# A change to a kernel

A Trainium2 kernel in Tile for eight cores. Each change is traced through the code before it is run; then its result is given, and at the end why.

## The inputs

From the reference program:

~~~python
kernel_name = 'mk_conv_seq_d4_conv_nchw16_498f11'
~~~

The reference program's inputs, by name, type and shape, before any split over the cores:

~~~text
x: bfloat16 [4, 16, 512, 512]
L0_conv_pos_w: bfloat16 [16, 1, 3, 3]
L0_conv_pos_b: bfloat16 [16]
L0_conv_alpha1: bfloat16 [1, 1, 16]
L0_conv_beta1: bfloat16 [1, 1, 16]
L0_conv_color1: bfloat16 [16, 16]
L0_conv_qkv_w: bfloat16 [48, 16]
L0_conv_qkv_b: bfloat16 [48]
L0_conv_proj_w: bfloat16 [16, 16]
L0_conv_proj_b: bfloat16 [16]
L0_conv_alpha2: bfloat16 [1, 1, 16]
L0_conv_beta2: bfloat16 [1, 1, 16]
L0_conv_color2: bfloat16 [16, 16]
L0_conv_fc1_w: bfloat16 [64, 16]
L0_conv_fc1_b: bfloat16 [64]
L0_conv_fc2_w: bfloat16 [16, 64]
L0_conv_fc2_b: bfloat16 [16]
L1_conv_weight: bfloat16 [16, 16, 3, 3]
L1_conv_gamma: bfloat16 [16]
L1_conv_beta: bfloat16 [16]
L2_conv_w1: bfloat16 [16, 16, 3, 3]
L2_conv_b1: bfloat16 [16]
L2_conv_w2: bfloat16 [16, 16, 3, 3]
L2_conv_b2: bfloat16 [16]
L3_conv_conv_w: bfloat16 [16, 16, 3, 3]
L3_conv_w1: bfloat16 [128, 16]
L3_conv_b1: bfloat16 [128]
L3_conv_w2: bfloat16 [16, 128]
L3_conv_b2: bfloat16 [16]
~~~

## The kernel

This version passes the check below. Parts that the changes do not touch are left out, as marked.

~~~python
import numpy as np
import concourse.bass as bass
import concourse.replica_groups as rg
from concourse import mybir
from concourse.libnrt import PhysicalAddress
F = mybir.ActivationFunctionType
A = mybir.AluOpType
bf = mybir.dt.bfloat16
f32 = mybir.dt.float32
# ... lines 10 to 16 stand in the diff
def const_tables():
    p = np.arange(128)
    j, c = p // 16, p % 16
    q = np.arange(128)
    jq, cq = q // 16, q % 16
    cols = {}
    cols["I"] = (p[:, None] == q[None]) * 1.0
    cols["MJ"] = (j[:, None] == jq[None]) * 1.0
    for h in range(2):
        cols[f"MV{h}"] = (j[:, None] == jq[None]) * (cq[None] // 8 == h)
    cols["AVG"] = (c[:, None] == cq[None]) / 64.0
    cols["MP"] = (j[:, None] % 2 == np.arange(2)[None]) * 1.0
    cols["HP"] = (p[:, None] // 64 == np.arange(2)[None]) * 1.0
    cols["KM"] = np.stack([(j % 2 == pp) * (c // 8 == h) for pp in range(2) for h in range(2)], 1)
    e = np.zeros((128, 48))
# ... lines 32 to 34 left out
    cols["E48"] = e
    cols["R16"] = (p[:, None] == cq[None]) * 1.0
    cols["R64"] = (p[:, None] == (q % 64)[None]) * 1.0
    cols["ONE"] = np.ones((128, 128))
    dr = p[:, None] // 16 - q[None] // 16
# ... lines 40 to 45 stand in the diff
    off, arrs, o = {}, [], 0
    for k, v in cols.items():
        off[k] = (o, v.shape[1])
        o += v.shape[1]
        arrs.append(np.asarray(v, np.float32))
    flags = np.zeros((8, 128, 4), np.float32)
    for r in range(8):
        half = r % 2
        tb = (p // 16) % 2
        flags[r, :, 0] = np.where(tb == 0, half, 1)
        flags[r, :, 1] = np.where(tb == 1, 1 - half, 1)
# ... lines 57 to 60 left out
def kernel(tc, ins, outs):
    nc = tc.nc
    V, S, T, G = nc.vector, nc.scalar, nc.tensor, nc.gpsimd
    out = outs[0]
    pid = nc.partition_id()
    half = pid % 2
# ... lines 67 to 70 left out
    ins = {k: v[:] for k, v in ins.items()}
    out = out[:]
    x = ins["x"]
    def dram(ap):
        return ap
# ... lines 76 to 81 stand in the diff
        nc.gpsimd.dma_start(out=FL[:], in_=flagd[:][bass.ds(pid, 1)].rearrange("o p f -> (o p) f"))
        Cb = cp.tile([128, tab.shape[1]], bf, name="Cb")
        def cst(k, dt=bf, rows=128):
            o, n = off[k]
            return (Cb if dt == bf else C32)[0:rows, o:o + n]
        lhT = cp.tile([128, 4, 3, 128], bf, name="lhT")
        lhH = cp.tile([96, 4, 128], bf, name="lhH")
        lqT = cp.tile([128, 3, 128], f16, name="lqT")
        lqH = cp.tile([96, 128], f16, name="lqH")
        wq = cp.tile([128, 128], bf, name="wq")
        wk = cp.tile([128, 128], bf, name="wk")
        wv = cp.tile([128, 2, 128], bf, name="wv")
# ... lines 94 to 104 left out
        KM = cst("KM", f32)
        E48 = cst("E48")
        def conv(pst, LT, LH, X, w, H, hw):
            for dx in range(3):
                T.matmul(pst, LT[:, dx, :], X[:, w, dx:dx + 512], start=dx == 0, stop=False)
            T.matmul(pst, LH, H[:, hw, :], start=False, stop=True)
        def halo(eng, H, X, w0, n, ring):
            def put(h0, o, r0, p0, m, dx):
                while m > 0:
                    k = min(m, ring - r0 % ring)
                    eng.dma_start(out=H[h0:h0 + 16, o:o + k, :], in_=X[p0:p0 + 16, r0 % ring:r0 % ring + k, dx:dx + 512])
                    o, r0, m = o + k, r0 + k, m - k
            for dx in range(3):
                a = max(w0, 1)
                if a < w0 + n:
                    put(32 * dx, a - w0, a - 1, 112, w0 + n - a, dx)
                b = min(w0 + n, 32)
                if b > w0:
# ... lines 123 to 141 stand in the diff
                return psM.tile([128, 512], f32, name="pm")
            Vt = [sc.tile([128, 8, 4, 48], bf, name=f"Vt{i}") for i in range(3)]
            for t in Vt:
# ... lines 145 to 155 stand in the diff
                G.memset(H[:, 0:n, 0:1], 0.0)
                G.memset(H[:, 0:n, 511:512], 0.0)
                def rows(r0, m):
                    return bass.ds(half * 248 + r0, m, step=8) if m > 1 else bass.ds(half * 248 + r0, 1)
                for r in range(8):
                    nc.sync.dma_start(out=X[16 * r:16 * r + 16, 0:n, 1:513], in_=x[0, :, rows(8 * w0 + r, n), :])
                for tb in range(2):
                    for dx in range(3):
                        h0 = 32 * dx + 16 * tb
                        dlo, dhi = max(0, 1 - dx), min(512, 513 - dx)
                        cs = slice(dlo + dx - 1, dhi + dx - 1)
                        wa = 0
                        if tb == 0 and k == 0:
                            nc.sync.dma_start(out=H[h0:h0 + 16, 0:1, dlo:dhi], in_=x[0, :, bass.ds(half * 247, 1), cs])
                            wa = 1
                        if tb == 1 and k == 4:
                            nc.sync.dma_start(out=H[h0:h0 + 16, 0:1, dlo:dhi], in_=x[0, :, bass.ds(half * 247 + 264, 1), cs])
# ... lines 173 to 178 stand in the diff
            def convw(k, w):
                X, H = XS[k]
                pm = pmt()
                conv(pm[:], lhT[:, 0], lhH[:, 0], X, w, H, w)
                V.scalar_tensor_tensor(x1As[k][:, w, :], pm[:], wr10[:, 9:10], X[:, w, 1:513], A.add, A.add)
            def to_b(k):
                a_move(k, x1d[k], x1As[k], True)
                fw = 512 if k < 4 else 64
                x1B = sp.tile([128, 4096], bf, name="x1B")
                b_move(k, x1d[k], x1B[:, 0:8 * fw], False)
                x1Bs[k] = x1B[:, 0:8 * fw].rearrange("p (r x) -> p r x", r=8)
            def reorder(k, hf):
# ... lines 191 to 198 left out
            def grp(b, i, k, hf, gi):
                o = Grp()
                o.b, o.i, o.k, o.hf, o.gi = b, i, k, hf, gi
                o.P = {}
                return o
            def xg(o):
                return x1ws[o.k, o.hf][:, 8 * o.gi:8 * o.gi + 8, :]
            def kmm(o):
                pm = pmt()
                T.matmul(pm[:], wk[:], xg(o).rearrange("p w m -> p (w m)"), start=True, stop=True)
                o.ks = sp.tile([128, 512], bf, name="ks")
                V.tensor_copy(o.ks[:], pm[:])
            def qmm(o):
                pm = pmt()
# ... lines 213 to 225 stand in the diff
                    o.vt = Vt[vcount[0] % 3]
                    vcount[0] += 1
                pm = pmt()
                for wi in range(4):
                    for h in range(2):
                        T.matmul(pm[64 * h:64 * h + 64, 128 * wi:128 * wi + 128], xg(o)[:, 4 * wb + wi, :], wv[:, h, :], start=True, stop=True)
                V.tensor_copy(o.vt[:, 4 * wb:4 * wb + 4, :, :].rearrange("p w t (z c) -> p w t z c", c=16)[:, :, :, 0:3:2, :],
                              pm[:].rearrange("p (w t z c) -> p w t z c", w=4, t=4, z=2))
# ... lines 234 to 245 left out
            def dd(o):
                o.pd = psO.tile([128, 512], f32, name="pd")
                for q in range(2):
                    for t in range(4):
                        T.matmul(o.pd[32 * t:32 * t + 32, :], E48[:, 16 * q:16 * q + 32], o.P[2 * (t // 2) + q][:, t % 2, :], start=q == 0, stop=q == 1)
            def pv(o):
                o.po = psO.tile([128, 512], f32, name="po")
                for w in range(8):
                    for q in range(2):
                        for t in range(4):
                            T.matmul(o.po[32 * t:32 * t + 32, 64 * w:64 * w + 64], o.vt[:, w, t, 16 * q:16 * q + 32],
                                     o.P[2 * (t // 2) + q][:, t % 2, 64 * w:64 * w + 64], start=q == 0, stop=q == 1)
            def lnr(o):
                o.l = sp.tile([128, 512], f32, name="ld_")
                S.activation(o.l[:], o.pd[:], F.Ln)
# ... lines 261 to 268 stand in the diff
            def proj(o):
                pm = pmt()
                T.matmul(pm[:], wp[:], o.o[:], start=True, stop=True)
                V.scalar_tensor_tensor(x2s[o.b][:, o.i, :], pm[:], bcol(1), xg(o).rearrange("p w m -> p (w m)"), A.add, A.add)
            def fc1(o):
                x2g = x2s[o.b][:, o.i, :]
                o.h1 = sp.tile([128, 4, 512], bf, name="h1")
                for tp in range(2):
                    un = psS.tile([128, 2, 512], f32, name="un")
                    for ti in range(2):
                        t = 2 * tp + ti
                        T.matmul(un[:, ti, :], wf1[32 * t:32 * t + 32].rearrange("p a b -> p (a b)"), x2g[32 * t:32 * t + 32, :], start=True, stop=True)
                    S.activation(o.h1[:, 2 * tp:2 * tp + 2, :], un[:], F.Gelu, bias=b1f[:, 0:1])
            def fc2(o):
                pf = psO.tile([128, 512], f32, name="po" if o.i % 2 else "pd")
                for t in range(4):
                    T.matmul(pf[32 * t:32 * t + 32, :], wf2[:].rearrange("p a b -> p (a b)"), o.h1[:, t, :], start=True, stop=True)
                vw = sp.tile([128, 512], bf, name="vw")
                V.scalar_tensor_tensor(vw[:], pf[:], bcol(2), x2s[o.b][:, o.i, :], A.add, A.add)
                V.tensor_reduce(mxs[:, o.n:o.n + 1], vw[:], AX, A.max, apply_absolute_value=True)
                k = o.k
                fw = 512 if k < 4 else 64
                if k not in vBs:
                    vBs[k] = sp.tile([128, 4096], bf, name="vB")
# ... lines 293 to 309 stand in the diff
                    o.P[u] = sp.tile([128, 2, 512], bf, name="Pt", bufs=6)
                for t in range(4):
                    un = psS.tile([128, 2, 512], f32, name="un")
                    for q in range(2):
                        for w in range(8):
                            T.matmul(un[64 * (w % 2):64 * (w % 2) + 64, q, 128 * (w // 2):128 * (w // 2) + 128], o.qs[32 * t:32 * t + 32, 64 * w:64 * w + 64],
                                     o.kz[32 * t:32 * t + 32, q, w].rearrange("p h m -> p (h m)"), start=True, stop=True)
                    u3 = un[:].rearrange("p q (a m) -> p (q a) m", m=64)
                    mx = sc.tile([128, 3, 16], f32, name="mx")
                    V.tensor_reduce(mx[:, 0, :], u3, AX, A.max)
                    e = sp.tile([128, 16, 64], f32, name="e", tag="h1")
                    V.tensor_tensor(e[:], u3, mx[:, 0, :].unsqueeze(2).to_broadcast([128, 16, 64]), A.subtract)
                    S.activation(e[:], e[:], F.Exp)
                    V.tensor_reduce(mx[:, 1, :], e[:], AX, A.add)
                    V.reciprocal(mx[:, 2, :], mx[:, 1, :])
                    pn = sp.tile([128, 2, 512], bf, name="Pt", bufs=6)
                    V.tensor_tensor(pn[:].rearrange("p q (a m) -> p (q a) m", m=64), e[:], mx[:, 2, :].unsqueeze(2).to_broadcast([128, 16, 64]), A.mult)
                    for q in range(2):
                        pm = pmt()
                        for wq in range(4):
# ... lines 330 to 338 stand in the diff
                                fw = 512 if o.k < 4 else 64
                                x1B = sp.tile([128, 4096], bf, name="x1B")
                                b_move(o.k, x1d[o.k], x1B[:, 0:8 * fw], False)
                                x1Bs[o.k] = x1B[:, 0:8 * fw].rearrange("p (r x) -> p r x", r=8)
                            reorder(o.k, o.hf)
                        qk(o)
                        vv(o, 0)
                        vv(o, 1)
                        safe(o)
                        pv(o)
# ... lines 349 to 356 stand in the diff
            flat = [o for bt in groups for o in bt]
            for i, o in enumerate(flat):
                o.n = i
            nsb = tc.no_sync_barrier
            wp_cm = tc.sbuf_pool(name="wprep", bufs=1)
            wp_ = wp_cm.__enter__()
            loads(0)
            def ld(name, shape, src, eng=nc.scalar):
                t = wp_.tile(shape, bf, name=name)
                eng.dma_start(out=t[:], in_=src[:])
                return t
# ... lines 368 to 375 stand in the diff
            for i, k in enumerate(CW):
                n = 9 if i == 0 else 144
                nc.scalar.dma_start(out=Wn[:, i, 0:n], in_=ins[k].rearrange("o i a b -> o (i a b)"))
# ... lines 379 to 425 left out
            def transpose(src, n, m, nm):
                p = ps([m, n])
                T.matmul(p, src[:], cst("I", bf, n)[:, 0:n], start=True, stop=True)
                tb = wp_.tile([m, n], bf, name=nm + "b")
# ... lines 430 to 506 left out
            def late_weights():
                wf = wp_.tile([16, 144], f32, name="wf")
                V.tensor_copy(wf[:], Wn[:, 4, :])
                wm = wp_.tile([16, 1], f32, name="wm")
# ... lines 511 to 548 left out
            def late_weights2():
                for cv in range(1, 5):
                    p = ps([128, 512])
                    for dx in range(3):
                        T.matmul(p[:, dx * 128:dx * 128 + 128], TT[:, cv, dx, :], cst("I"), start=True, stop=True)
                    T.matmul(p[0:96, 384:512], TH[:, cv, :], cst("I"), start=True, stop=True)
                    dT, dH = (lhT[:, cv], lhH[:, cv]) if cv < 4 else (lqT[:], lqH[:])
# ... lines 556 to 559 left out
                convw(1, w)
            to_b(1)
            loads(2)
# ... lines 563 to 569 stand in the diff
            def steps(o, prev, pp, nxt, nx2):
                scores(o, 0)
                nsb()
                while deferred:
                    deferred.pop(0)()
                    nsb()
# ... lines 576 to 581 stand in the diff
                    pv(prev)
                    nsb()
                if nxt:
                    vv(nxt, 0)
# ... lines 586 to 600 left out
                if pp:
                    proj(pp)
# ... lines 603 to 607 left out
            for b in range(4):
                x2s[b] = sp.tile([128, 9, 512], bf, name="x2c", bufs=1)
                G_ = groups[b]
                nsb()
                S.preload_act_table_set("natural_log_exp_and_others")
# ... lines 613 to 619 stand in the diff
                        reorder(b + 1, 0)
                    if i == 5 and b == 3:
                        reorder(4, 0)
                    steps(o, at(i - 1), at(i - 2), at(i + 1), at(i + 2))
                cv = b + 2
                ncv = CH[cv][1] if cv < 5 else 0
                z, y = G_[-1], G_[-2]
# ... lines 627 to 630 left out
                norm(y)
                nsb()
                pv(z)
# ... lines 634 to 655 stand in the diff
                        nsb()
                    if last:
                        fc2(last)
# ... lines 659 to 666 stand in the diff
                    last = o
                deferred.append(lambda o=last: fc2(o))
                if ncv >= L:
                    deferred.append(lambda cv=cv, w=ncv - 1: convw(cv, w))
                if ncv:
# ... lines 672 to 674 left out
                            loads(cv + 1)
                    deferred.append(fin)
                if b == 3:
# ... lines 678 to 731 stand in the diff
            sel = sl.tile([128, 2], f32, name="sel")
            V.tensor_scalar(sel[:], ag[:, 0, :], FL[:, 2:3], None, A.mult)
            V.scalar_tensor_tensor(sel[:], ag[:, 1, :], FL[:, 3:4], sel[:], A.mult, A.add)
            me = cp.tile([128, 2], f32, name="me")
            V.tensor_tensor(me[:, 0:1], sel[:, 0:1], Kc[:], A.add)
            V.scalar_tensor_tensor(me[:, 1:2], me[:, 0:1], me[:, 0:1], sel[:, 1:2], A.mult, A.add)
            meall = cp.tile([128, 8, 2], f32, name="meall")
            with tc.collective(replica_groups=GROUP, shared_outs=[meall[:]], sems=1) as cc:
                (recv,) = cc.sems
                cc.remote_dma_broadcast_einops(meall[:], me[:], remote_sem=recv, repeat="R p f -> S p R f")
                cc.wait_inc(recv, 16, acquire=[meall[:]])
            sm = sl.tile([128, 2], f32, name="sm")
            V.tensor_reduce(sm[:], meall[:].rearrange("p r f -> p f r"), AX, A.add)
            p = pl.tile([128, 512], f32, name="p")
            T.matmul(p[:, 0:2], cst("AVG", f32), sm[:], start=True, stop=True)
            g = sl.tile([128, 8], f32, name="g")
            V.tensor_copy(g[:, 0:2], p[:, 0:2])
            V.scalar_tensor_tensor(g[:, 2:3], g[:, 0:1], g[:, 0:1], g[:, 1:2], A.mult, A.subtract)
            V.scalar_tensor_tensor(g[:, 3:4], alpha[:], 1.0 / 127.0, wstep[:], A.mult, A.mult)
            V.scalar_tensor_tensor(g[:, 4:5], g[:, 3:4], g[:, 3:4], g[:, 2:3], A.mult, A.mult)
            V.tensor_scalar(g[:, 4:5], g[:, 4:5], -1.0, 0.0, A.mult, A.max)
            V.tensor_scalar(g[:, 4:5], g[:, 4:5], 1e-5, None, A.add)
            S.activation(g[:, 5:6], g[:, 4:5], F.Sqrt)
            V.reciprocal(g[:, 6:7], g[:, 5:6])
# ... lines 756 to 775 stand in the diff
                if w0 == 0:
# ... lines 777 to 793 stand in the diff
                p = pc.tile([128, 512], f32, name="pcv")
                conv(p[:], lhT[:, 2], lhH[:, 2], hm, w % RW, Hh, w - h0)
                V.scalar_tensor_tensor(x2[:, w % RW, 1:513], p[:], bcol(6), xL[:, w, 1:513], A.add, A.add)
            Y, PO, HH = {}, {}, {}
            def c3(w):
                Hh, h0 = HT[3, w]
                p = pc.tile([128, 512], f32, name="pcv")
                conv(p[:], lhT[:, 3], lhH[:, 3], x2, w % RW, Hh, w - h0)
                Y[w] = s2.tile([128, 512], bf, name="y3")
                S.copy(Y[w][:], p[:])
            def w1(w, q):
                uns = [pu.tile([128, 2, 512], f32, name="un2") for _ in range(2)]
# ... lines 806 to 812 stand in the diff
                        V.tensor_scalar(h[:], uns[tp][:], b31[:, 0:1], 0.0, A.add, A.max)
                    HH[w, q, tp] = h
            def w2(w):
                PO[w] = pw.tile([128, 512], f32, name="po2")
                for qq in range(2):
# ... lines 818 to 879 stand in the diff
                nsb()
# ... lines 881 to 894 stand in the diff
                        if wx >= 4 and wx % 4 == 0:
                            prep(st, X, wx - 4)
# ... lines 897 to 905 stand in the diff
~~~

## The check

Each version is built for the chip and then run in the instruction-level simulator with its race detector on. The run must end, and the outputs must be finite and agree with the reference within bounds. A version can fail by a data race, a semaphore race, a deadlock, NaN or inf, wrong values, a read of memory that it has not written, or a refusal by the build. The simulator fills memory that was never written with NaN and refuses most reads of bytes that still belong to an earlier tile. Tile gives a tile its slot at its first write; tiles of one tag take their slots in the order in which the code first writes them, while other ready work may be reordered; a deadlock over slots is found when the kernel is built.

## Change 1, to the kernel above

~~~diff
--- before.py
+++ after.py
@@ -10,7 +10,7 @@
 f16 = mybir.dt.float16
 AX = mybir.AxisListType.X
 GROUP = [list(range(8))]
-GUARD = 6000.0
+GUARD = 1850.0
 CH = [(0, 8), (8, 8), (16, 8), (24, 8), (32, 1)]
 def input_shard_spec():
     return {"x": (("core_a", "core_b"), None, None, None)}
@@ -40,6 +40,7 @@
     big = {}
     for dy in range(3):
         big[f"M{dy}"] = (dr == dy - 1) * (c[:, None] == cq[None])
+    cols["TB"] = np.stack([(p // 16) % 2 == 0, (p // 16) % 2 == 1], 1)
     hx, ht = p // 32, (p // 16) % 2
     big["HM"] = (c[:, None] == cq[None]) * np.where(ht[:, None] == 0, q[None] // 16 == 0, q[None] // 16 == 7) * (p[:, None] < 96)
     cols["SEL"] = (np.arange(9)[None] == (2 * ht * 3 + hx)[:, None]) * (p[:, None] < 96)
@@ -76,6 +77,13 @@
     with tc.sbuf_pool(name="const", bufs=1) as cp, tc.tile_pool(name="dr", bufs=1, space=bass.MemoryType.DRAM) as dp:
         x1d = [dp.tile([8, 16, 8, 512], bf, name=f"x1d{i}") for i in range(4)] + [dp.tile([8, 16, 8, 64], bf, name="x1d4")]
         vd = [dp.tile([8, 16, 8, 512], bf, name=f"vd{i}") for i in range(4)] + [dp.tile([8, 16, 8, 64], bf, name="vd4")]
+        mall = cp.tile([128, 8, 1], f32, name="mall")
+        alpha = cp.tile([128, 1], f32, name="alpha")
+        inv = cp.tile([128, 1], f32, name="inv")
+        scl = cp.tile([128, 2], f32, name="scl")
+        m1 = cp.tile([128, 1], f32, name="m1")
+        m2 = cp.tile([1, 1], f32, name="m2")
+        m3 = cp.tile([128, 1], f32, name="m3")
         C32 = cp.tile([128, tab.shape[1]], f32, name="C32")
         nc.scalar.dma_start(out=C32[:], in_=tabd[:])
         FL = cp.tile([128, 4], f32, name="FL")
@@ -123,19 +131,23 @@
                     put(32 * dx + 16, 0, w0 + 1, 0, b - w0, dx)
         def mv(d, s_, store):
             nc.sync.dma_start(out=d if store else s_, in_=s_ if store else d)
-        def a_move(k, d, t, store):
+        def a_move(k, d, t, store, x0=0, x1=512):
             for r in range(8):
                 if k < 4:
-                    mv(d[:, :, r, :].rearrange("w c x -> c w x"), t[16 * r:16 * r + 16, :, :], store)
+                    mv(d[:, :, r, x0:x1].rearrange("w c x -> c w x"), t[16 * r:16 * r + 16, :, x0:x1], store)
                 else:
                     mv(d[:, :, r, :].rearrange("j c x -> c j x"), t[16 * r:16 * r + 16, 0, :].rearrange("c (j x) -> c j x", j=8), store)
         def b_move(k, d, t, store):
             mv(d[:].rearrange("j c r x -> (j c) (r x)"), t, store)
-        vp_cm = tc.sbuf_pool(name="vp", bufs=1)
+        vp_cm = tc.sbuf_pool(name="vp", bufs=1, side="right")
         vp = vp_cm.__enter__()
-        vAll = vp.tile([128, 33, 512], bf, name="vAll")
-        vA = [vAll[:, w0:w0 + n, :] for w0, n in CH]
+        vAll = vp.tile([128, 33, 514], bf, name="vAll")
+        vA = [vAll[:, w0:w0 + n, 1:513] for w0, n in CH]
         mxs = vp.tile([128, 33], f32, name="mxs")
+        xh_cm = tc.sbuf_pool(name="xh", bufs=2, side="right")
+        xh = xh_cm.__enter__()
+        vh_cm = tc.sbuf_pool(name="vh", bufs=1, side="right")
+        vhs = []
         with tc.sbuf_pool(name="p1", bufs=2) as sp, tc.sbuf_pool(name="p1c", bufs=1) as sc, \
                 tc.psum_pool(name="psS", bufs=2) as psS, tc.psum_pool(name="psO", bufs=1) as psO, tc.psum_pool(name="psM", bufs=2) as psM:
             def pmt():
@@ -145,11 +157,11 @@
                 G.memset(t[:], 0.0)
             XS, x1As, x1Bs, x1ws, vBs, x2s = {}, {}, {}, {}, {}, {}
             acc = sc.tile([128, 512], f32, name="acc")
-            G.memset(acc[:], 0.0)
+            gm = sc.tile([128, 8], f32, name="gm")
             def loads(k):
                 w0, n = CH[k]
-                X = sp.tile([128, 8, 514], bf, name="X")
-                H = sp.tile([96, 8, 512], bf, name="H")
+                X = xh.tile([128, 8, 514], bf, name="X")
+                H = xh.tile([96, 8, 512], bf, name="H")
                 XS[k] = (X, H)
                 G.memset(X[:, 0:n, 0:1], 0.0)
                 G.memset(X[:, 0:n, 513:514], 0.0)
@@ -173,6 +185,20 @@
                             continue
                         nc.sync.dma_start(out=H[h0:h0 + 16, wa:n, dlo:dhi], in_=x[0, :, rows(8 * (w0 + wa) + (-1 if tb == 0 else 8), n - wa), cs])
                 x1As[k] = sp.tile([128, 8, 512], bf, name="x1A", bufs=1)
+            def vhalo(k):
+                vH = vhs[0]
+                eng = nc.gpsimd if k == 3 else nc.sync
+                w0 = CH[k][0]
+                for dx in range(3):
+                    dlo, dhi = max(0, 1 - dx), min(512, 513 - dx)
+                    cs = slice(dlo + dx - 1, dhi + dx - 1)
+                    top, bot = vH[32 * dx:32 * dx + 16], vH[32 * dx + 16:32 * dx + 32]
+                    if k == 4:
+                        eng.dma_start(out=bot[:, 31, dlo:dhi], in_=vA[4][0:16, 0, cs])
+                        continue
+                    eng.dma_start(out=top[:, w0 + 1:w0 + 9, dlo:dhi], in_=vd[k][:, :, 7, cs].rearrange("w c x -> c w x"))
+                    j0 = 1 if k == 0 else 0
+                    eng.dma_start(out=bot[:, w0 - 1 + j0:w0 + 7, dlo:dhi], in_=vd[k][j0:8, :, 0, cs].rearrange("w c x -> c w x"))
             def flagfix(k):
                 H = XS[k][1]
                 V.tensor_scalar(H[:, 0, :], H[:, 0, :], FL[0:96, k // 4:k // 4 + 1], None, A.mult)
@@ -213,13 +239,15 @@
                 T.matmul(pm[:], wq[:], xg(o).rearrange("p w m -> p (w m)"), start=True, stop=True)
                 o.qs = sp.tile([128, 512], bf, name="qs", bufs=3)
                 V.tensor_scalar(o.qs[:], pm[:], bcol(8), None, A.add)
+            def kzz(o):
                 o.kz = sp.tile([128, 2, 8, 2, 64], bf, name="kz", bufs=3)
                 for q in range(2):
                     for h in range(2):
-                        (G if q and h else V).tensor_scalar(o.kz[:, q, :, h, :], o.ks[:].rearrange("p (w m) -> p w m", w=8), KM[:, 2 * q + h:2 * q + h + 1], None, A.mult)
+                        V.tensor_scalar(o.kz[:, q, :, h, :], o.ks[:].rearrange("p (w m) -> p w m", w=8), KM[:, 2 * q + h:2 * q + h + 1], None, A.mult)
             def qk(o):
                 kmm(o)
                 qmm(o)
+                kzz(o)
             vcount = [0]
             def vv(o, wb):
                 if wb == 0:
@@ -261,8 +289,11 @@
             def rexp(o):
                 o.R = sp.tile([128, 512], f32, name="R")
                 S.activation(o.R[:], o.l[:], F.Exp, scale=-1.0)
-                G.tensor_tensor(o.l[:], o.l[:], o.l[:], A.mult)
-                G.tensor_tensor(acc[:], acc[:], o.l[:], A.add)
+                if o.i == 0:
+                    G.tensor_tensor(acc[:], o.l[:], o.l[:], A.mult)
+                else:
+                    G.tensor_tensor(o.l[:], o.l[:], o.l[:], A.mult)
+                    G.tensor_tensor(acc[:], acc[:], o.l[:], A.add)
             def norm(o):
                 o.o = sp.tile([128, 512], bf, name="o")
                 V.tensor_tensor(o.o[:], o.po[:], o.R[:], A.mult)
@@ -293,17 +324,24 @@
                 vBf = vBs[k][:, 0:8 * fw].rearrange("p (r x) -> p r x", r=8)
                 c0 = 256 * o.hf + 64 * o.gi
                 G.tensor_copy(vBf[:, :, c0:c0 + 64].rearrange("p r (w x) -> p w r x", x=8), vw[:].rearrange("p (w r x) -> p w r x", w=8, r=8))
-                if c0 + 64 == fw:
+                if k == 3 and o.gi == 3:
+                    x0 = 256 * o.hf
+                    mv(vd[k][:, :, :, x0:x0 + 256].rearrange("j c r x -> (j c) r x"), vBf[:, :, x0:x0 + 256], True)
+                    a_move(k, vd[k], vA[k], False, x0, x0 + 256)
+                    if o.hf:
+                        vhalo(k)
+                elif c0 + 64 == fw:
                     b_move(k, vd[k], vBs[k][:, 0:8 * fw], True)
                     a_move(k, vd[k], vA[k], False)
+                    if vhs:
+                        vhalo(k)
             def guard():
-                gm = sc.tile([128, 2], f32, name="gm")
-                V.tensor_reduce(gm[:, 0:1], acc[:], AX, A.max)
+                V.tensor_reduce(gm[:, 5:6], gm[:, 0:4], AX, A.max)
                 pm = pmt()
-                T.matmul(pm[0:1, 0:128], gm[:, 0:1], cst("I", f32), start=True, stop=True)
-                V.tensor_reduce(gm[0:1, 1:2], pm[0:1, 0:128], AX, A.max)
+                T.matmul(pm[0:1, 0:128], gm[:, 5:6], cst("I", f32), start=True, stop=True)
+                V.tensor_reduce(gm[0:1, 6:7], pm[0:1, 0:128], AX, A.max)
                 okf = sc.tile([1, 1], mybir.dt.int32, name="okf")
-                V.tensor_scalar(okf[:], gm[0:1, 1:2], GUARD, None, A.is_le)
+                V.tensor_scalar(okf[:], gm[0:1, 6:7], GUARD, None, A.is_le)
                 return okf
             def safe(o):
                 for u in range(4):
@@ -330,9 +368,10 @@
                             T.matmul(pm[:, 128 * wq:128 * wq + 128], pn[:, q, 128 * wq:128 * wq + 128], cst("I"), start=True, stop=True)
                         V.tensor_copy(o.P[2 * (t // 2) + q][:, t % 2, :], pm[:])
             def fallback():
+                keep = dict(vBs)
                 vBs.clear()
                 for b, bt in enumerate(groups):
-                    x2s[b] = sp.tile([128, 9, 512], bf, name="x2c", bufs=1)
+                    x2s[b] = x2s[3]
                     for o in bt:
                         if o.gi == 0:
                             if o.hf == 0:
@@ -349,8 +388,11 @@
                         o.o = sp.tile([128, 512], bf, name="o")
                         V.tensor_copy(o.o[:], o.po[:])
                         proj(o)
-                        fc1(o)
-                        fc2(o)
+                        if b < 3:
+                            fc1(o)
+                            fc2(o)
+                vBs.clear()
+                vBs.update(keep)
             batches = [[(k, hf, gi) for hf in range(2) for gi in range(4)] for k in range(4)]
             batches[3].append((4, 0, 0))
             groups = [[grp(b, i, *t) for i, t in enumerate(bt)] for b, bt in enumerate(batches)]
@@ -368,8 +410,8 @@
             def ps(shape, name="pp"):
                 return pmt()[0:shape[0], 0:shape[1]]
             CW = ["L0_conv_pos_w", "L2_conv_w1", "L2_conv_w2", "L3_conv_conv_w", "L1_conv_weight"]
-            v3 = vA[3].rearrange("p w x -> p (w x)")
-            C2 = vA[2].rearrange("p w x -> p (w x)")[:, 0:512]
+            v3 = vAll[:, 24:32, :].rearrange("p w x -> p (w x)")
+            C2 = vAll[:, 16, 0:512]
             nc.scalar.dma_start(out=C2, in_=tab2d[:])
             Wn = v3[0:16, 3200:3920].rearrange("p (v c) -> p v c", v=5)
             nc.scalar.dma_start(out=Wn[:, 0, 9:10], in_=ins["L0_conv_pos_b"].rearrange("(c o) -> c o", o=1))
@@ -563,7 +605,8 @@
             nsb()
             reorder(0, 0)
             qk(flat[0])
-            qk(flat[1])
+            kmm(flat[1])
+            qmm(flat[1])
             vv(flat[0], 0)
             vv(flat[0], 1)
             deferred = []
@@ -576,6 +619,9 @@
                 if pp:
                     norm(pp)
                     nsb()
+                if nxt:
+                    kzz(nxt)
+                    nsb()
                 if prev:
                     dd(prev)
                     nsb()
@@ -613,7 +659,17 @@
                 nsb()
                 L = len(G_)
                 at = lambda i: G_[i] if 0 <= i < L else None
+                if b == 3:
+                    xh_cm.__exit__(None, None, None)
+                    vH = vh_cm.__enter__().tile([96, 33, 512], bf, name="vH")
+                    vhs.append(vH)
+                    G.memset(vH[:, :, 0:1], 0.0)
+                    G.memset(vH[:, :, 511:512], 0.0)
+                    G.memset(vH[:, 0, :], 0.0)
+                    G.memset(vH[:, 32, :], 0.0)
                 for i, o in enumerate(G_):
+                    if b == 3 and i in (2, 3):
+                        vhalo(i - 2)
                     if i == 1:
                         reorder(b, 1)
                     if i == 5 and b < 3:
@@ -634,22 +690,33 @@
                 nsb()
                 proj(y)
                 nsb()
+                V.tensor_reduce(gm[:, b:b + 1], acc[:], AX, A.max)
                 if b == 3:
                     okf = guard()
+                    norm(z)
+                    nsb()
+                    proj(z)
+                    nsb()
+                    wp_cm.__exit__(None, None, None)
+                    okv = nc.values_load(okf[0:1, 0:1], min_val=0, max_val=1)
+                    with tc.If(okv == 0):
+                        fallback()
                     nsb()
                 if b == 0:
                     late_weights2()
+                    G.memset(vAll[:, :, 0:1], 0.0)
+                    G.memset(vAll[:, :, 513:514], 0.0)
                     nsb()
                 last = None
-                for i, o in enumerate(G_):
+                for i, o in enumerate(G_ if b < 3 else G_[-1:] + G_[:-1]):
                     fc1(o)
                     nsb()
-                    if i == 0:
+                    if i == 0 and b < 3:
                         norm(z)
                         nsb()
                         proj(z)
                         nsb()
-                    elif i <= ncv:
+                    elif 0 < i <= ncv:
                         if cv == 4:
                             flagfix(4)
                         convw(cv, i - 1)
@@ -659,8 +726,10 @@
                         nsb()
                     if b < 3 and i >= L - 2:
                         nf = groups[b + 1][i - L + 2]
-                        qk(nf)
+                        kmm(nf)
+                        qmm(nf)
                         if nf.i == 0:
+                            kzz(nf)
                             vv(nf, 0)
                             vv(nf, 1)
                         nsb()
@@ -678,54 +747,43 @@
                     while deferred:
                         deferred.pop(0)()
                 nsb()
-            wp_cm.__exit__(None, None, None)
-            okv = nc.values_load(okf[0:1, 0:1], min_val=0, max_val=1)
-            with tc.If(okv == 0):
-                fallback()
-        mall = cp.tile([128, 8, 1], f32, name="mall")
-        alpha = cp.tile([128, 1], f32, name="alpha")
-        inv = cp.tile([128, 1], f32, name="inv")
-        with tc.sbuf_pool(name="b1", bufs=1) as sb, tc.psum_pool(name="b1p", bufs=1) as pb:
-            m1 = sb.tile([128, 1], f32, name="m1")
             V.tensor_reduce(m1[:], mxs[:], AX, A.max)
-            p = pb.tile([1, 128], f32, name="p")
-            T.matmul(p[:], m1[:], cst("I", f32), start=True, stop=True)
-            m2 = sb.tile([1, 1], f32, name="m2")
-            V.tensor_reduce(m2[:], p[:], AX, A.max)
-            p2 = pb.tile([128, 1], f32, name="p2")
-            T.matmul(p2[:], cst("ONE", f32, 1), m2[:], start=True, stop=True)
-            m3 = cp.tile([128, 1], f32, name="m3")
-            V.tensor_copy(m3[:], p2[:])
-            with tc.collective(replica_groups=GROUP, shared_outs=[mall[:]], sems=1) as cc:
-                (recv,) = cc.sems
-                cc.remote_dma_broadcast_einops(mall[:], m3[:], remote_sem=recv, repeat="R p f -> S p R f")
-                cc.wait_inc(recv, 16, acquire=[mall[:]])
-            V.tensor_reduce(alpha[:], mall[:].rearrange("p r f -> p (r f)"), AX, A.max)
-            V.reciprocal(inv[:], alpha[:])
-            V.tensor_scalar(inv[:], inv[:], 127.0, None, A.mult)
-        xp_cm = tc.sbuf_pool(name="xp", bufs=1, side="right") if False else tc.sbuf_pool(name="xp", bufs=1)
-        xp = xp_cm.__enter__()
-        xL = xp.tile([128, 33, 514], bf, name="xL")
-        G.memset(xL[:, :, 0:1], 0.0)
-        G.memset(xL[:, :, 513:514], 0.0)
-        scl = xp.tile([128, 2], f32, name="scl")
-        with tc.sbuf_pool(name="l1", bufs=1) as sl, tc.psum_pool(name="l1p", bufs=4) as pl:
-            q16 = sl.tile([128, 33, 514], f16, name="q16")
-            HQ = sl.tile([96, 33, 512], f16, name="HQ")
-            G.memset(q16[:, :, 0:1], 1536.0)
-            G.memset(q16[:, :, 513:514], 1536.0)
-            G.memset(HQ[:, 0, :], 1536.0)
-            G.memset(HQ[:, 32, :], 1536.0)
+            p = pmt()
+            T.matmul(p[0:1, 0:128], m1[:], cst("I", f32), start=True, stop=True)
+            V.tensor_reduce(m2[:], p[0:1, 0:128], AX, A.max)
+            p = pmt()
+            T.matmul(p[:, 0:1], cst("ONE", f32, 1), m2[:], start=True, stop=True)
+            V.tensor_copy(m3[:], p[:, 0:1])
+        with tc.collective(replica_groups=GROUP, shared_outs=[mall[:]], sems=1) as cc:
+            (recv,) = cc.sems
+            cc.remote_dma_broadcast_einops(mall[:], m3[:], remote_sem=recv, repeat="R p f -> S p R f")
+            cc.wait_inc(recv, 16, acquire=[mall[:]])
+        V.tensor_reduce(alpha[:], mall[:].rearrange("p r f -> p (r f)"), AX, A.max)
+        V.reciprocal(inv[:], alpha[:])
+        V.tensor_scalar(inv[:], inv[:], 127.0, None, A.mult)
+        xL = vAll
+        q16, HQ = vAll[:].bitcast(f16), vH[:].bitcast(f16)
+        with tc.sbuf_pool(name="l1", bufs=1) as sl, tc.psum_pool(name="l1p", bufs=6) as pl:
             st = sl.tile([128, 33, 6], f32, name="st")
-            for k, (w0, n) in enumerate(CH):
-                V.tensor_scalar(q16[:, w0:w0 + n, 1:513], vA[k], inv[:, 0:1], 1536.0, A.mult, A.add)
-            for (w0, n) in CH:
-                halo(nc.sync, HQ[:, w0:w0 + n], q16, w0, n, 64)
+            CL = [(0, 2), (2, 6), (8, 8), (16, 8), (24, 9)]
+            def quant(w0, n):
+                V.tensor_scalar(q16[:, w0:w0 + n, :], vAll[:, w0:w0 + n, :], inv[:, 0:1], 1536.0, A.mult, A.add)
+                V.tensor_scalar(HQ[:, w0:w0 + n, :], vH[:, w0:w0 + n, :], inv[0:96, 0:1], 1536.0, A.mult, A.add)
+            quant(*CL[0])
+            for i, (w0, n) in enumerate(CL):
+                if i + 1 < len(CL):
+                    quant(*CL[i + 1])
+                nsb()
                 for w in range(w0, w0 + n):
                     p = pl.tile([128, 512], f32, name="p")
                     conv(p[:], lqT, lqH[:], q16, w, HQ, w)
                     V.bn_stats(st[:, w, :], p[:])
                     S.activation(xL[:, w, 1:513], p[:], F.Identity, bias=Kc[:, 0:1])
+                    if w in (8, 16, 24):
+                        halo(nc.sync, vH[:, w - 8:w], xL, w - 8, 8, 64)
+                G.memset(xL[:, w0:w0 + n, 0:1], 0.0)
+                G.memset(xL[:, w0:w0 + n, 513:514], 0.0)
+            halo(nc.sync, vH[:, 24:33], xL, 24, 9, 64)
             ag = sl.tile([128, 2, 2], f32, name="ag")
             V.bn_aggr(ag[:, 0, :], st[:, 0:32, :])
             V.bn_aggr(ag[:, 1, :], st[:, 1:33, :])
@@ -756,20 +814,19 @@
             V.scalar_tensor_tensor(scl[:, 0:1], g[:, 6:7], g[:, 3:4], bcol(3), A.mult, A.mult)
             V.scalar_tensor_tensor(g[:, 7:8], g[:, 0:1], -1.0, scl[:, 0:1], A.mult, A.mult)
             V.tensor_tensor(scl[:, 1:2], g[:, 7:8], bcol(4), A.add)
-        PIECES = [(0, 4), (4, 4), (8, 4), (12, 4), (16, 4), (20, 4), (24, 4), (28, 2), (30, 2)]
-        od = nc.dram_tensor("od", [16, 264, 512], bf)
+        PIECES = [(2 * i, 2) for i in range(15)] + [(30, 1), (31, 1)]
         with tc.sbuf_pool(name="p2", bufs=1) as s1, tc.sbuf_pool(name="p2r", bufs=2) as s2, \
                 tc.psum_pool(name="pc", bufs=2) as pc, tc.psum_pool(name="pu", bufs=2) as pu, tc.psum_pool(name="pw", bufs=2) as pw:
             RW = 16
             hm = s1.tile([128, RW, 514], bf, name="hm")
             x2 = s1.tile([128, RW, 514], bf, name="x2")
             OR = s1.tile([128, 12, 512], bf, name="OR")
-            slots = [vAll[0:112].rearrange("p w x -> p (w x)")[:, 0:16384], s1.tile([112, 16384], bf, name="slot1")[:]]
+            slots = [s1.tile([128, 7, 1024], bf, name=f"slot{i}") for i in range(2)]
             for t in (hm, x2):
                 G.memset(t[:, :, 0:1], 0.0)
                 G.memset(t[:, :, 513:514], 0.0)
-            Hs = {i: [s1.tile([96, 4, 512], bf, name=f"H{i}{j}") for j in range(2)] for i in range(1, 4)}
-            hcnt = {1: 0, 2: 0, 3: 0}
+            Hs = {i: [s1.tile([96, 4, 512], bf, name=f"H{i}{j}") for j in range(2)] for i in range(2, 4)}
+            hcnt = {2: 0, 3: 0}
             def gethalo(i, X, w0, n):
                 Hh = Hs[i][hcnt[i] % 2]
                 hcnt[i] += 1
@@ -777,17 +834,22 @@
                     G.memset(Hh[:, 0, :], 0.0)
                 if w0 + n == 33:
                     V.memset(Hh[:, n - 1, :], 0.0)
-                halo(nc.sync, Hh, X, w0, n, 64 if i == 1 else RW)
+                halo(nc.sync, Hh, X, w0, n, RW)
                 return Hh
             def stage0(w0, n):
-                a = xL[:, w0:w0 + n, 1:513]
-                V.tensor_scalar(a, a, scl[:, 0:1], scl[:, 1:2], A.mult, A.add)
-                V.tensor_scalar(a, a, 0.0, 6.0, A.max, A.min)
+                b = vH[:, w0:w0 + n, :]
+                for a, m in ((xL[:, w0:w0 + n, 1:513], 128), (b, 96)):
+                    V.tensor_scalar(a, a, scl[0:m, 0:1], scl[0:m, 1:2], A.mult, A.add)
+                    V.tensor_scalar(a, a, 0.0, 6.0, A.max, A.min)
+                V.memset(b[0:32, :, 0:1], 0.0)
+                V.memset(b[64:96, :, 511:512], 0.0)
+                for wz, tb in ((0, 1), (32, 0)):
+                    if w0 <= wz < w0 + n:
+                        V.tensor_scalar(vH[:, wz, :], vH[:, wz, :], cst("TB", f32, 96)[:, tb:tb + 1], None, A.mult)
             HT = {}
             def c1(w):
-                Hh, h0 = HT[1, w]
                 p = pc.tile([128, 512], f32, name="pcv")
-                conv(p[:], lhT[:, 1], lhH[:, 1], xL, w, Hh, w - h0)
+                conv(p[:], lhT[:, 1], lhH[:, 1], xL, w, vH, w)
                 S.activation(hm[:, w % RW, 1:513], p[:], F.Relu, bias=bcol(5))
             def c2(w):
                 Hh, h0 = HT[2, w]
@@ -806,7 +868,7 @@
                 for t in range(4):
                     T.matmul(uns[t // 2][:, t % 2, :], w31[32 * t:32 * t + 32, q, :], Y[w][32 * t:32 * t + 32, :], start=True, stop=True)
                 for tp in range(2):
-                    h = s2.tile([128, 2, 512], bf, name="h3", bufs=6)
+                    h = s2.tile([128, 2, 512], bf, name="h3", bufs=8)
                     if tp == 0:
                         S.activation(h[:], uns[tp][:], F.Relu, bias=b31[:, 0:1])
                     else:
@@ -818,62 +880,58 @@
                     for t in range(4):
                         T.matmul(PO[w][32 * t:32 * t + 32, :], w32[:, 16 - 16 * qq:48 - 16 * qq], HH[w, qq, t // 2][:, t % 2, :], start=qq == 0, stop=qq == 1)
                 V.scalar_tensor_tensor(OR[:, w % 12, :], PO[w][:], bcol(7), x2[:, w % RW, 1:513], A.add, A.add)
-            def rowdma(dst, w0, n):
-                o = 0
-                while n > 0:
-                    m = min(n, 12 - w0 % 12)
-                    for r in range(8):
-                        rs = bass.ds(8 * o + r, m, step=8) if m > 1 else bass.ds(8 * o + r, 1)
-                        G.dma_start(out=dst[:, rs, :], in_=OR[16 * r:16 * r + 16, w0 % 12:w0 % 12 + m, :])
-                    w0 += m
-                    o += m
-                    n -= m
+            def orow(eng, r, w, src):
+                y = 256 * (r % 2) + 8 * w
+                eng.dma_start(out=out[r // 2, :, y:y + 8, :].rearrange("c r x -> r c x"), in_=src)
+            def flush(c):
+                a0, m = PIECES[c]
+                for i in range(m):
+                    for r in range(1, 8):
+                        orow(G, r, a0 + i, slots[c % 2][:, r - 1, 512 * i:512 * i + 512])
             def send(c):
                 a0, m = PIECES[c]
-                slot = slots[c % 2][:, 0:m * 4096]
+                slot = slots[c % 2][:]
+                for w in range(a0, a0 + m):
+                    orow(nc.sync, 0, w, OR[:, w % 12, :])
                 with tc.collective(replica_groups=GROUP, shared_outs=[slot], sems=1, alternate_barrier_sems=True) as cc:
                     for arm in tc.SwitchCoreId([mybir.EngineType.Pool], n=128):
                         rank = arm.logical % 8
                         root = PhysicalAddress.from_phys(rg.logical_to_physical_core_id(arm.logical - rank, 0))
                         if rank:
                             mk = rg.get_dma_mask_from_physical(arm.pa.phys, root.phys)
-                            a = rank % 2 + a0
-                            rows = od[:, 8 * a:8 * (a + m), :]
-                            rowdma(rows, a, m)
-                            cc.remote_dma(slot[16 * rank - 16:16 * rank, :], rows.rearrange("c y x -> c (y x)"), remote_sem=cc.sems[0],
-                                          pid=root.pnc, routing_id=root.rid, dma_engine_mask=mk)
+                            for i in range(m):
+                                cc.remote_dma(slot[:, rank - 1, 512 * i:512 * i + 512], OR[:, (a0 + i + rank % 2) % 12, :], remote_sem=cc.sems[0],
+                                              pid=root.pnc, routing_id=root.rid, dma_engine_mask=mk)
                         else:
                             tot = 0
-                            rowdma(out[0, :, 8 * a0:8 * (a0 + m), :], a0, m)
                             cc.wait_entry_barrier(synchronizes=[slot])
                             for r in range(1, 8):
                                 s = PhysicalAddress.from_phys(rg.logical_to_physical_core_id(arm.logical + r, 0))
-                                tot += bin(rg.get_dma_mask_from_physical(s.phys, arm.pa.phys)).count("1")
+                                tot += m * bin(rg.get_dma_mask_from_physical(s.phys, arm.pa.phys)).count("1")
+                            if c:
+                                flush(c - 1)
                             cc.wait_inc(cc.sems[0], tot, acquire=[slot])
-                            for r in range(1, 8):
-                                dst = out[r // 2, :, 256 * (r % 2) + 8 * a0:256 * (r % 2) + 8 * (a0 + m), :]
-                                G.dma_start(out=dst.rearrange("c y x -> c (y x)"), in_=slot[16 * r - 16:16 * r, :])
-            D2, D3 = 7, 14
+                            if c == len(PIECES) - 1:
+                                flush(c)
+            D2, D3 = 8, 16
             def prep(st, X, w):
                 n = min(4, 33 - w)
                 Hh = gethalo(st, X, w, n)
                 for i in range(n):
                     HT[st, w + i] = (Hh, w)
-            stage0(0, 8)
-            prep(1, xL, 0)
-            stage0(8, 4)
+            S0 = [(0, 2), (2, 2), (4, 4), (8, 4)] + [(w, 4) for w in range(12, 28, 4)] + [(28, 5)]
             sent = 0
-            outd = 0
+            n0 = 0
             ok = lambda w: 0 <= w < 33
             for t in range(33 + D3 + 3):
                 wa, wb, wc, wm, wo = t, t - D2, t - D3, t - D3 - 1, t - D3 - 2
                 nsb()
+                while n0 < len(S0) and S0[n0][0] <= t + (2 if t < 4 else 5):
+                    stage0(*S0[n0])
+                    n0 += 1
+                nsb()
                 if ok(wa):
                     c1(wa)
-                    if wa % 4 == 0 and wa + 12 < 33:
-                        stage0(wa + 12, min(4, 33 - wa - 12))
-                    if wa % 4 == 0 and wa + 4 < 33:
-                        prep(1, xL, wa + 4)
                 nsb()
                 if ok(wm):
                     w1(wm, 0)
@@ -881,14 +939,14 @@
                 if ok(wb):
                     c2(wb)
                 nsb()
+                if ok(wc):
+                    c3(wc)
+                nsb()
+                if ok(wm):
+                    w1(wm, 1)
+                nsb()
                 if ok(wo):
                     w2(wo)
-                nsb()
-                if ok(wc):
-                    c3(wc)
-                nsb()
-                if ok(wm):
-                    w1(wm, 1)
                 nsb()
                 for st, wx, X in ((2, wa, hm), (3, wb, x2)):
                     if ok(wx):
@@ -897,9 +955,8 @@
                         if wx == 32:
                             prep(st, X, 32)
                 if ok(wo):
-                    outd = wo + 1
-                    while sent < len(PIECES) and outd >= sum(PIECES[sent]) + 1:
+                    while sent < len(PIECES) and wo + 1 >= sum(PIECES[sent]) + 1:
                         send(sent)
                         sent += 1
-        xp_cm.__exit__(None, None, None)
+            vh_cm.__exit__(None, None, None)
         vp_cm.__exit__(None, None, None)
~~~

### Trace

1. Hunks in order.
- GUARD 6000→1850; table column pair TB.
- scl, m1 and m2 move to pool `cp`; mall, alpha, inv and m3, already in `cp`, are allocated earlier.
- `a_move` gains a column range; vAll becomes [128,33,514]; `vp`, `xh`, `vh` sit on the right side; X and H move from `sp` to `xh`.
- acc loses its memset; gm becomes 8 columns; new `vhalo`.
- kz is split out into `kzz`; `rexp` restarts acc at i==0.
- fc2 stores k=3 in halves; guard and fallback run before the last fc1 pass, which takes z first.
- The Layer-1 input is quantised in place in vAll and vH; xL is vAll; conv1's halos live in vH.
- p2: 17 pieces, slots [128,7,1024], remote DMA straight from OR, D2/D3 = 8/16, h3 bufs 8.

2. Is vH written everywhere before `quant` reads it? The memsets cover columns 0 and 511 and rows 0 and 32. `top[:, w0 + 1:w0 + 9]` gives rows 1–8, 9–16, 17–24, 25–32. `bot[:, w0 - 1 + j0:w0 + 7]` gives 0–6, 7–14, 15–22, 23–30, and k=4 gives row 31. dx=0 fills 1:512 and dx=2 fills 0:511, so every byte has a writer. vhalo(0) and vhalo(1) run at b==3, i=2 and 3; vhalo(2) runs from the deferred `fc2(last)` in step 0, after `vhs.append(vH)`; vhalo(4) and vhalo(3) run from fc2.

3. Does `xh_cm.__exit__` at b==3 free tiles still needed? convw(4,0) runs at b=2, i=1 (`0 < i <= ncv`, ncv=1). With L=8 no convw(4) is deferred, and `to_b(4)` reads x1As, not X or H. fallback reads x1d and x1Bs. The printed lines show no later use of X or H.

4. acc: the first group writes it with `G.tensor_tensor(acc[:], o.l[:], o.l[:], A.mult)`. Each batch is reduced into `gm[:, b:b + 1]`, so columns 0–3 are filled before guard reads 0:4. A batch sum of at most 1850 keeps |ln| at or below 43, inside fp32 exp. guard needs rexp(z) first; that call is in left-out lines, but guard stood at the same place before and needed it too.

5. kz: qk(flat[0]) builds kz; flat[1] gets ks and qs, then `kzz(nxt)` in step 0, before `scores` of flat[1]. Across batches nf.i==0 gets kzz at once and nf.i==1 in the next step 0. ks has two slots: nf0 and nf1 fill them, and nf0's is read before a third kmm. The call for nx2 is left out; even if it were qk, a second kz with the same content would result.

6. fallback inside the If: norm(z) and proj(z) precede it, so no po, h1 or P tile is awaited across it. `x2s[b] = x2s[3]` is rewritten for all nine groups in the b=3 pass, which skips fc1/fc2; the main loop then runs them. vBs is restored to `keep`, holding no 3 or 4 yet. wp is closed earlier, but fc1 and fc2 ran in fallback after that close before, so their weights are not there.

7. z first: (4,0,0) has c0+64 = 64 = fw, so it is stored and loaded back and vhalo(4) reads `vA[4][0:16, 0, cs]`. For k=3, gi==3, hf=0 moves columns 0:256 and hf=1 moves 256:512, then vhalo(3). vd[3] is whole by then.

8. In-place quantisation: both types are 2 bytes and addresses match. `quant(*CL[i + 1])` touches rows the current chunk does not. Conv w reads only q16 row w and HQ row w; the activation writes row w after its PSUM result. vAll pads were zeroed at b==0 after late_weights2, so they become 1536.

9. halo at w=8 fills vH rows 0–7 from xL rows 0–8. Row 8's pads are not yet cleared (the memset follows the chunk), so dx=0 column 0 takes bits 0x6600, about 1.5e23 as bf16. Does this reach conv1? `V.memset(b[0:32, :, 0:1], 0.0)` and the one on b[64:96] column 511 overwrite it in stage0. Row 0's top and row 32's bottom still hold 1536 bits; they are finite, are clamped to 0..6, then multiplied by TB columns 1 and 0, which are zero exactly there.

10. stage0 coverage: t=0 takes (0,2),(2,2); t=2 (4,4); t=4 (8,4); t=7 (12,4); t=23 (28,5). Each row is ready before c1(t). All halo copies precede stage0 in program order.

11. Halo buffers with D2=8: prep at wx serves c2 at t=wx+4..wx+7, and the same buffer returns at wx+8. The exception is wx=32, where prep(28) and prep(32) both run and prep(32) takes prep(24)'s buffer while c2(25..27) are pending. It writes row 0 only (n=1); c2(24), the reader of row 0, ran earlier at t=32, and the others read rows 1–3. Stage 3 has the same gap of 8. x2 row w is last read at t=w+18 and overwritten at t=w+24.

12. h3: w1(w) and w1(w+1) make 4+4 tiles before w2(w); bufs is 8, so no cycle arises. Y has two live tiles for two slots. PSUM is 2+4+2 banks in p2; l1p has 6.

13. send: the last send is c=16 with a0=31, needing wo=32. Counts match: m remote DMAs per rank against `tot += m * bin(...)`. An odd rank's row a0+i+1 is 248+8(a+1)=256+8a, the y of `orow`. Slot c%2 is drained by flush(c) inside collective c+1, and collective c+2 declares it in shared_outs, so reuse is a tracked read-then-write; c=16 flushes itself. m=1 reads only the first 512 columns.

14. OR is now a remote source and a ring of 12: row a0 is overwritten ten windows after its send. Its operand is given to `cc.remote_dma`, so the read is visible to the tracker; how completion is counted is not printed, and the Trainium skill does not say.

15. `orow` pairs [8,16,512] with a [128,512] source: equal element counts and matching order (r, then c). Whether the builder demands equal ranks is not shown.

16. Space in p2: vAll 33924 + vH 33792, hm and x2 32896, OR 12288, slots 28672, Hs 16384, h3 16384, y3 2048, about 176 KB against about 185 KB before. In p1 vH exceeds xh by 960 bytes and vAll grows 132; the total is not printed.

17. No printed line yields a certain fault. The riskiest access is vH holding f16 bits read as bf16, closed by the stage0 memsets and TB. What remains uncertain is the rank mismatch in `orow` and the OR reuse. A pass is forecast.

Verdict before the run: it passes the check (chance of passing: 70 in 100).

### Result

The version passed the check.

## Why change 1 passed

A near version deadlocked:

~~~text
concourse.bass_interp.DeadlockException: Deadlock detected!
Tile h3_18361 (needed by I-18362, InstActivation from kernel.py::873) is waiting for a slot of tag 'h3' (without tag= or offset=, a tile's tag is its name) of pool 'p2r' (bufs=6); all of that tag's slots are held by h3_18288, h3_18290, h3_18314, h3_18316, h3_18335, h3_18337.
If the tiles on a line above must be live at the same time, raise bufs= for their tag or give some of them another tag.
Core 0, ins I-18364, InstTensorScalarPtr from kernel.py::875 deadlocked waiting for instruction I-18362, InstActivation from kernel.py::873 to start in instruction I-18364
[cut]
~~~

From that version to this one:

~~~diff
--- before.py
+++ after.py
@@ -869,5 +869,5 @@
                     T.matmul(uns[t // 2][:, t % 2, :], w31[32 * t:32 * t + 32, q, :], Y[w][32 * t:32 * t + 32, :], start=True, stop=True)
                 for tp in range(2):
-                    h = s2.tile([128, 2, 512], bf, name="h3", bufs=6)
+                    h = s2.tile([128, 2, 512], bf, name="h3", bufs=8)
                     if tp == 0:
                         S.activation(h[:], uns[tp][:], F.Relu, bias=b31[:, 0:1])
@@ -884,4 +884,9 @@
                 y = 256 * (r % 2) + 8 * w
                 eng.dma_start(out=out[r // 2, :, y:y + 8, :].rearrange("c r x -> r c x"), in_=src)
+            def flush(c):
+                a0, m = PIECES[c]
+                for i in range(m):
+                    for r in range(1, 8):
+                        orow(G, r, a0 + i, slots[c % 2][:, r - 1, 512 * i:512 * i + 512])
             def send(c):
                 a0, m = PIECES[c]
@@ -904,8 +909,9 @@
                                 s = PhysicalAddress.from_phys(rg.logical_to_physical_core_id(arm.logical + r, 0))
                                 tot += m * bin(rg.get_dma_mask_from_physical(s.phys, arm.pa.phys)).count("1")
+                            if c:
+                                flush(c - 1)
                             cc.wait_inc(cc.sems[0], tot, acquire=[slot])
-                            for i in range(m):
-                                for r in range(1, 8):
-                                    orow(G, r, a0 + i, slot[:, r - 1, 512 * i:512 * i + 512])
+                            if c == len(PIECES) - 1:
+                                flush(c)
             D2, D3 = 8, 16
             def prep(st, X, w):
~~~

The change moves `w2(wo)` behind `w1(wm, 1)`, with `wm = t - D3 - 1` and `wo = t - D3 - 2`. Each `w1(w, q)` writes two h3 tiles. At t=17 `w1(0, 0)` and `w1(0, 1)` take four; at t=18 `w1(1, 0)` and `w1(1, 1)` take four more, and only then does `w2(0)` read and release the first four. Eight tiles must therefore be live at once, which `bufs=8` allows. Under the old order `w2(0)` came between `w1(1, 0)` and `w1(1, 1)`, so the peak was 4+2=6 and `bufs=6` was enough.

The near version has the new order with six slots. Its message shows all six held by three pairs, likely `w1(w, 0)`, `w1(w, 1)` and `w1(w+1, 0)`. The seventh tile, needed by the activation I-18362 (the `tp == 0` arm), waits; I-18364, the `tp == 1` arm, is queued behind it. The release must come from `w2(w)`, which stands after that `w1`, with `nsb()` between them; that these barriers stop it from moving forward is likely.

The deciding rule, that tiles live together need that many slots of their tag, comes from the message. Moving the drain into `flush` leaves the h3 count alone; `bufs=6` with `flush` was not run.

On a chip. No chip run of this version is shown, and a pass in the simulator leaves that open.

The trace in hindsight. The forecast was right. Step 12 decided it: "w1(w) and w1(w+1) make 4+4 tiles before w2(w)" recounts to eight against eight slots. It does not say that the old order peaked at six, or that the `w2` move raised the need.

Recounted: 0x6600 as bf16 is 2^77, about 1.5e23; the p2 sum is 176388 bytes against 184580 before; 17 pieces, the last sent at wo=32.

Step 17 ranked vH riskiest; the near run points at h3 instead. The pass settles the rank mismatch in step 15 for the builder and, for the simulator, the OR reuse in step 14. Steps 4 and 5 leaned on left-out lines, and step 16 left the p1 total open.

To carry over. When a software-pipelined loop moves a consumer behind a later producer call, recount the tiles of that tag live at the consumer under the new order and compare the count with `bufs`.
